# A change to a kernel

A Trainium2 kernel in raw Bass. Each change is traced through the code before it is run; then its result is given, and at the end why.

## The inputs

From the reference program:

~~~python
kernel_name = 'mk_decoder_preln_d1_seqx_r8_17dff2'
~~~

The reference program's inputs, by name, type and shape:

~~~text
x: float32 [8, 128, 512]
ctx_4096: float32 [8, 128, 512]
L0_attn_Wq: float32 [512, 4096]
L0_attn_Wk: float32 [512, 1024]
L0_attn_Wv: float32 [512, 1024]
L0_attn_Wo: float32 [4096, 512]
L0_xattn_Wq: float32 [128, 128]
L0_xattn_bq: float32 [128]
L0_xattn_Wk: float32 [128, 128]
L0_xattn_bk: float32 [128]
L0_xattn_Wv: float32 [128, 128]
L0_xattn_bv: float32 [128]
L0_xattn_proj_k: float32 [512, 32]
L0_xattn_proj_v: float32 [512, 32]
L0_xattn_Wm: float32 [128, 128]
L0_xattn_bm: float32 [128]
L0_ffn_A_w: float32 [512, 512]
L0_ffn_B_w: float32 [512, 512]
L0_ffn_Wq_w: float32 [16, 512]
L0_ffn_keys: float32 [64, 16]
~~~

## The kernel

This version passes the check below. Parts that the changes do not touch are left out, as marked.

~~~python
import concourse.bass as bass
import numpy as np
from concourse import mybir
from contextlib import ExitStack
F32 = mybir.dt.float32
F32R = mybir.dt.float32r
BF16 = mybir.dt.bfloat16
ALU = mybir.AluOpType
ACT = mybir.ActivationFunctionType
AX = mybir.AxisListType
P = 128
B = 8
HID = 512
C = HID // P
KVH = 8
GRP = 4
H = KVH * GRP
D = 128
WIN = 64
BLK = 32
NB = P // BLK
SPAN = WIN + BLK
LW = [BLK * (i + 1) for i in range(NB)]
LO = [sum(LW[:i]) for i in range(NB)]
LT = sum(LW)
HALF = B // 2
N = KVH * B
NQ = N // HALF
VR = 3
THETA = 10000.0
GATE_NORM = 16.0
EPS = 1e-5
BIG = 1e30
XH, XK = 16, 32
XD = P // XH
XJ = XH * XK // P
NT = HID // P
E_NUM, RANK, TOP_K, RDIM = 64, 8, 16, 16
SCALING = 2.0
K_ID, K_COS, K_SIN, K_MS, K_ML = 0, P, 2 * P, 3 * P, 3 * P + NB * SPAN
K_AB = K_ML + HID
K_ALL = K_AB + P + LT
# ... lines 43 to 69 left out
XG = XH // XJ
R_HM, R_GM = 0, XH
R_WQ = R_GM + XG
R_WK, R_WV, R_WM, R_B = R_WQ + P, R_WQ + 2 * P, R_WQ + 3 * P, R_WQ + 4 * P
R_ALL = R_B + 4
BY_HEAD = np.arange(P).reshape(XD, XH).T.reshape(P)
def head_masks():
    head = np.arange(P)[:, None] // XD
    return np.concatenate([head == np.arange(XH)[None, :], head % XG == np.arange(XG)[None, :]], 1).astype(np.float32)
# ... lines 79 to 93 left out
UNITS = weight_units()
SLOTS = 4
NUMBER = {u[:3]: i for i, u in enumerate(UNITS)}
LOADS = [2 if u[0] == "kv" else 1 for u in UNITS]
def landed(u):
    return 16 * sum(LOADS[v] for v in range(u % SLOTS, u + 1, SLOTS))
def units_at(n):
    return [i for i, u in enumerate(UNITS) if u[3] == n]
BASE = 16512
KB = 1024
# ... lines 104 to 106 left out
def program(nc, ctx, x, consts, small, ctxT, proj, keysT, Wr, Wq, Wk, Wv, Wo, AT, BT, out):
    sem = lambda n: ctx.enter_context(nc.semaphore(n))
    at = lambda n, s, o, d=F32: nc.alloc_sbuf_tensor_at(n, s, d, offset=BASE + o)
    taken = [0]
    def sb(name, shape, dtype=F32):
        size = int(np.prod(shape[1:])) * (2 if dtype == BF16 else 4)
        place = taken[0]
        taken[0] += -(-size // 32) * 32
        assert BASE + taken[0] <= 229344, (name, taken[0])
        return at(name, shape, place, dtype)
# ... lines 117 to 131 left out
    xs = sb("xs", [P, B, HID])
# ... lines 133 to 158 left out
    router = sb("router", [P, C, E_NUM])
# ... lines 160 to 182 left out
    mv3 = sb("mv3", [P, 2])
    ve3 = sb("ve3", [P, 1])
    ln3 = sb("ln3", [P, 1])
    y3 = sb("y3", [P, 1])
    nta3 = sb("nta3", [P, 1])
    ntb3 = sb("ntb3", [P, 1])
    rs3 = sb("rs3", [P, 1])
    xmx = sb("xmx", [P, 2, XH])
    xsm = sb("xsm", [P, 2, XH])
    xrz = sb("xrz", [P, 2, XH])
    top = sb("top", [P, 8])
# ... lines 194 to 196 left out
    grz = sb("grz", [P, 1])
# ... lines 198 to 201 left out
    gt = sb("gt", [P, E_NUM])
    hms = sb("hms", [P, XH])
    kvb = sb("kvb", [P, 2, XK])
    WQ, WOH = 32 * KB, 64 * KB
    FIN = 148 * KB
# ... lines 207 to 220 left out
    h3 = at("h3", [P, HID], WOH + 6 * KB)
    vbT = at("vbT", [P, 2, P], WOH + 8 * KB)
    h3T = at("h3T", [P, C, P], WOH + 12 * KB)
    zg = at("zg", [P, HID], WOH + 14 * KB)
    zs = at("zs", [P, HID], WOH + 16 * KB)
    fs = at("fs", [P, HID], WOH + 18 * KB)
    h3T_hi, h3T_lo, zgT_hi, zgT_lo = (at(n, [P, C, P], 96 * KB + 2 * KB * i, F32R)
                                      for i, n in enumerate(("h3T_hi", "h3T_lo", "zgT_hi", "zgT_lo")))
    fin = at("fin", [P, 2, HID], FIN)
    ident = cst[:, K_ID:K_ID + P]
    mask_w = cst[:, K_MS:K_MS + NB * SPAN]
    mask_l = cst[:, K_ML:K_ML + HID]
    wqT, wkT, wvT, wmT = (cs[:, o:o + P] for o in (R_WQ, R_WK, R_WV, R_WM))
# ... lines 234 to 236 left out
    bank = [ctx.enter_context(nc.psum_tensor(f"bank{i}", [P, HID], F32)) for i in range(8)]
    Qp, TQ, TE, Sp, Lp, PO, Wp, Kp = bank
    h_banks = [Sp, Lp, TQ, TE]
    b_query, b_mix, b_route, b_z = Qp, PO, Kp, Wp
    b_scores, b_turned, b_f = (TQ, TE), Sp, Lp
    x_in = [sem(f"x_in{b}") for b in range(B)]
    ident_in = sem("ident_in")
    consts_in = sem("consts_in")
# ... lines 245 to 343 left out
    xsub_ok = sem("xsub_ok")
# ... lines 345 to 354 left out
    moments3 = sem("moments3")
    ve3_ok = sem("ve3_ok")
    ln3_ok = sem("ln3_ok")
    y3_ok = sem("y3_ok")
    newton3 = sem("newton3")
    h3_ok = sem("h3_ok")
    h3T_ps = sem("h3T_ps")
    h3T_ok = sem("h3T_ok")
    h3T_lo_ok = sem("h3T_lo_ok")
    router_ok = sem("router_ok")
    rs_ps = sem("rs_ps")
    sc_ok = sem("sc_ok")
# ... lines 367 to 369 left out
    gate_steps = sem("gate_steps")
    z_ps = sem("z_ps")
    zs_ok = sem("zs_ok")
    fs_ok = sem("fs_ok")
    zg_ok = sem("zg_ok")
    zT_ps = sem("zT_ps")
    zT_ok = sem("zT_ok")
    zT_lo_ok = sem("zT_lo_ok")
    f_ps = sem("f_ps")
    fin_ok = sem("fin_ok")
    stored = [sem("stored0"), sem("stored1")]
    def spread(ap, n):
        return ap.unsqueeze(2).broadcast_to([ap.shape[0], ap.shape[1], n])
    def table(lo, n):
        return cst[:, lo:lo + D].unsqueeze(1).broadcast_to([P, n, D])
    def banded(to=SPAN):
        return pw[:, 0:NB * (P + BLK)].rearrange("p (i s) -> p i s", i=NB)[:, :, 0:to]
    def steps(n, lag):
        return 0 <= n - lag < N
# ... lines 389 to 393 left out
    def _(sp):
        def load(u):
            kind, k, c, _ = UNITS[u]
            if u >= SLOTS:
                sp.wait_ge(w_ok, u - SLOTS + 1)
            to = raw[:, u % SLOTS, :]
            if kind == "kv":
                to = to.rearrange("p (c d) -> p c d", c=2)
                for a, of in enumerate((Wk, Wv)):
                    rows = of[2 * c * P:(2 * c + 2) * P, k * D:(k + 1) * D]
                    sp.dma_start(to[:, :, a * D:(a + 1) * D], rows.rearrange("(c p) n -> p c n", p=P)).then_inc(raw_in[u % SLOTS], 16)
            elif kind == "o":
                sp.dma_start(to, Wo[(GRP * k + c) * P:(GRP * k + c + 1) * P, :]).then_inc(raw_in[u % SLOTS], 16)
            elif k < KVH:
                sp.dma_start(to, Wq[c * P:(c + 1) * P, k * GRP * D:(k + 1) * GRP * D]).then_inc(raw_in[u % SLOTS], 16)
            else:
                sp.dma_start(to, (AT, BT)[k - KVH][c * P:(c + 1) * P, :]).then_inc(raw_in[u % SLOTS], 16)
        for b in range(B):
            sp.dma_start(xs[:, b, :], x[b]).then_inc(x_in[b], 16)
            if b == 1:
                sp.dma_start(ident, consts[:, K_ID:K_ID + P]).then_inc(ident_in, 16)
            if b == HALF - 1:
                load(0)
                load(1)
        load(2)
        load(3)
        sp.dma_start(cst[:, K_COS:K_AB], consts[:, K_COS:K_AB]).then_inc(consts_in, 16)
        sp.dma_start(dec[:, B - 1, :], consts[:, K_AB:K_ALL]).then_inc(sums_in, 16)
        load(4)
        load(5)
        sp.dma_start(proj_sb[:, :, :], proj.rearrange("(c p) k -> p c k", p=P)).then_inc(ctx_in, 16)
        for c in range(NT):
            sp.dma_start(ctx_sb[:, c, :, :], ctxT[:, c * P:(c + 1) * P, :].rearrange("b p d -> p b d")).then_inc(ctx_in, 16)
        sp.dma_start(cs[:, :], small).then_inc(small_in, 16)
        sp.dma_start(wr[:, :], Wr).then_inc(router_in, 16)
        sp.dma_start(keys[:, :], keysT).then_inc(router_in, 16)
        for u in range(6, len(UNITS)):
            load(u)
        for b in range(B):
            sp.wait_ge(fin_ok, b + 1)
            sp.dma_start(out[b], fin[:, b % 2, :]).then_inc(stored[b % 2], 16)
        for done in stored:
            sp.wait_ge(done, 16 * B // 2)
    @block.tensor
    def _(pe):
        def of_token(b):
            return [[t[:, c, b * P:(b + 1) * P] for c in range(C)] for t in (hT_hi, hT_lo)]
# ... lines 441 to 580 left out
        def query(b):
            pe.wait_ge(h2_ok, b + 1)
            if b >= 2:
                pe.wait_ge(vbT_ok, b - 1)
            elif b == 1:
                pe.wait_ge(qx_ok, 1)
            else:
                pe.wait_ge(q_ok, N)
            pe.matmul(b_query[:, :], wqT, h2[:, b % 2, :], start=True, stop=True).then_inc(qx_ps, 1)
        def xscores(b, i):
            t = NT * b + i
            pe.wait_ge(qx_ok, b + 1)
            pe.wait_ge(kbd_ok, b + 1)
            if t == 0:
                pe.wait_ge(qrT_ok, N)
            if t == 1:
                pe.wait_ge(qdT_ok, N)
            if t >= 2:
                pe.wait_ge(xsub_ok, t - 1)
            pe.matmul(b_scores[t % 2][:, :], qx[:, b % 2, i * P:(i + 1) * P],
                      kbd[:, b % 2, :, :].rearrange("p h k -> p (h k)"), start=True, stop=True).then_inc(xs_ps, 1)
# ... lines 602 to 669 left out
        def xtranspose(t):
            pe.wait_ge(xn_ok, t + 1)
            if t:
                pe.wait_ge(xt_ok, t)
            else:
                pe.wait_ge(ssub_ok, N)
            for j in range(XJ):
                mm = pe.transpose(b_turned[:, j * P:(j + 1) * P],
                                  ex[:, t % 3, :, :].rearrange("p h k -> p (h k)")[:, j * P:(j + 1) * P], ident)
            mm.then_inc(xt_ps, 1)
        def vtranspose(b):
            pe.wait_ge(vbd_ok, b + 1)
            pe.wait_ge(qx_ok, min(b + 2, B))
            pe.transpose(b_query[:, 0:P], vbd[:, :, :].rearrange("p h k -> p (h k)"), ident).then_inc(vbT_ps, 1)
        def xmix(b):
            pe.wait_ge(xt_ok, NT * b + NT)
            pe.wait_ge(vbT_ok, b + 1)
            if b:
                pe.wait_ge(x2_ok, b)
            else:
                pe.wait_ge(ob_ok, N)
            for j in range(XJ):
                own = slice(j * P // XJ, (j + 1) * P // XJ)
                mm = pe.matmul(b_mix[own, :], vbT[:, b % 2, own], pxT[:, b % 2, j, :], start=True, stop=True)
            mm.then_inc(xv_ps, 1)
        def xout(b):
            pe.wait_ge(xo_ok, b + 1)
            pe.matmul(b_mix[:, :], wmT, xo[:, :], start=True, stop=True).then_inc(wm_ps, 1)
        def tokens(b):
            pe.wait_ge(h3_ok, b + 1)
            if b:
                pe.wait_ge(sc_ok, b)
            else:
                pe.wait_ge(dec_ok, N)
            for c in range(C):
                mm = pe.transpose(b_route[:, c * P:(c + 1) * P], h3[:, c * P:(c + 1) * P], ident)
            mm.then_inc(h3T_ps, 1)
        def router_scores(b):
            pe.wait_ge(h3T_ok, b + 1)
            for c in range(C):
                mm = pe.matmul(b_route[:, 0:E_NUM], h3T[:, c, :], router[:, c, :], start=(c == 0), stop=(c == C - 1))
            mm.then_inc(rs_ps, 1)
        def high_part(to, hi, a):
            for c in range(C):
                pe.matmul(to[:, :], hi[:, c, :], wq_hi[a][:, c, :], start=(c == 0), stop=False)
        def low_parts(to, hi, lo, a):
            for c in range(C):
                pe.matmul(to[:, :], hi[:, c, :], wq_lo[a][:, c, :], start=False, stop=False)
            for c in range(C):
                mm = pe.matmul(to[:, :], lo[:, c, :], wq_hi[a][:, c, :], start=False, stop=(c == C - 1))
            return mm
        def begin_down(b):
            if b:
                pe.wait_ge(zT_lo_ok, b)
            else:
                pe.wait_ge(w_ok, NUMBER["q", KVH, C - 1] + 1)
                pe.wait_ge(x1_ok, N)
            pe.wait_ge(h3T_ok, b + 1)
            high_part(b_z, h3T_hi, 0)
        def end_down(b):
            pe.wait_ge(h3T_lo_ok, b + 1)
            low_parts(b_z, h3T_hi, h3T_lo, 0).then_inc(z_ps, 1)
        def turn(b):
            pe.wait_ge(zg_ok, b + 1)
            for c in range(C):
                mm = pe.transpose(b_z[:, c * P:(c + 1) * P], zg[:, c * P:(c + 1) * P], ident)
            mm.then_inc(zT_ps, 1)
        def begin_up(b):
            if b:
                pe.wait_ge(fs_ok, b)
            else:
                pe.wait_ge(lin_ok, N)
                pe.wait_ge(bt_ok, C)
            pe.wait_ge(zT_ok, b + 1)
            high_part(b_f, zgT_hi, 1)
        def end_up(b):
            pe.wait_ge(zT_lo_ok, b + 1)
            low_parts(b_f, zgT_hi, zgT_lo, 1).then_inc(f_ps, 1)
        for s in range(B + 3):
            fa, fb = s - 2, s - 3
            attends, mixes, routes, leaves = s < B, 1 <= s <= B, 0 <= fa < B, 0 <= fb
            if 1 <= s < B:
                xscores(s, 0)
            if mixes:
                xtranspose(NT * s - 2)
            if leaves:
                end_down(fb)
            if 1 <= s < B - 1:
                query(s + 1)
            if 1 <= s < B:
                xscores(s, 1)
            if mixes:
                xtranspose(NT * s - 1)
            if routes:
                tokens(fa)
            if leaves:
                turn(fb)
            if attends:
                vtranspose(s)
            if mixes:
                xmix(s - 1)
            if attends:
                xscores(s, 2)
                xtranspose(NT * s)
            if routes:
                router_scores(fa)
            if mixes:
                xout(s - 1)
            if leaves:
                begin_up(fb)
            if attends:
                xscores(s, 3)
                xtranspose(NT * s + 1)
            if leaves:
                end_up(fb)
            if routes:
                begin_down(fa)
    @block.scalar
    def _(act):
        act.preload_act_table_set("natural_log_exp_and_others")
        def rsqrt(g):
            of = slice(g * HALF, (g + 1) * HALF)
            act.wait_ge(var_ok, g + 1)
            act.activation(lnv[:, of], veps[:, of], ACT.Ln).then_inc(lnv_ok, 1)
            act.wait_ge(lnv_ok, g + 1)
            act.activation(rstd[:, of], lnv[:, of], ACT.Exp, scale=-0.5).then_inc(std_ok, 1)
        def hi_h(b):
            act.wait_ge(hT_ps, b + 1)
            act.activation(hT_hi[:, :, b * P:(b + 1) * P], h_banks[b % 4][:, :].rearrange("p (c t) -> p c t", c=C),
                           ACT.Copy).then_inc(hT_ok, 1)
        def hi(u):
            kind, k, c, _ = UNITS[u]
            act.wait_ge(raw_in[u % SLOTS], landed(u))
            source = raw[:, u % SLOTS, :]
            if kind == "kv":
                if k >= 1:
                    act.wait_ge(kv_ps, 4 * k)
                act.activation(wkv_hi[:, 2 * c:2 * c + 2, :], source.rearrange("p (c d) -> p c d", c=2), ACT.Copy).then_inc(hi_ok, 1)
            elif kind == "o":
                if k >= 2:
                    act.wait_ge(w_ps, B * (k - 1))
                if k == 1:
                    act.wait_ge(hT_ps, B)
                    act.wait_ge(router_ok, 1)
                act.activation(wo_hi[k % 2][:, c, :], source, ACT.Copy).then_inc(hi_ok, 1)
            else:
                if k >= 2:
                    act.wait_ge(q_ps, B * (k - 1))
                if k == 1:
                    act.wait_ge(cp_ps, 1)
                act.activation(wq_hi[k % 2][:, c, :], source, ACT.Copy).then_inc(hi_ok, 1)
# ... lines 821 to 903 left out
        def rsqrt2(g):
            of = slice(g * HALF, (g + 1) * HALF)
            act.wait_ge(ve2_ok, g + 1)
            act.activation(ln2[:, of], ve2[:, of], ACT.Ln).then_inc(ln2_ok, 1)
            act.wait_ge(ln2_ok, g + 1)
            act.activation(y2[:, of], ln2[:, of], ACT.Exp, scale=-0.5).then_inc(y2_ok, 1)
        def copy_query(b):
            act.wait_ge(qx_ps, b + 1)
            if b >= 2:
                act.wait_ge(xs_ps, NT * (b - 1))
            act.activation(qx[:, b % 2, :], b_query[:, :], ACT.Identity, bias=bq).then_inc(qx_ok, 1)
        def xexp(t):
            act.wait_ge(xsub_ok, t + 1)
            act.activation(ex[:, t % 3, :, :], ex[:, t % 3, :, :], ACT.Exp).then_inc(xexp_ok, 1)
# ... lines 918 to 1008 left out
            if n == N + 2:
                xexp(1)
        rsqrt2(1)
        def rsqrt3(b):
            act.wait_ge(ve3_ok, b + 1)
            act.activation(ln3[:, :], ve3[:, :], ACT.Ln).then_inc(ln3_ok, 1)
            act.wait_ge(ln3_ok, b + 1)
            act.activation(y3[:, :], ln3[:, :], ACT.Exp, scale=-0.5).then_inc(y3_ok, 1)
        def copy_xt(b, i):
            t = NT * b + i
            act.wait_ge(xt_ps, t + 1)
            if b >= 2:
                act.wait_ge(xv_ps, b - 1)
            act.activation(pxT[:, b % 2, :, i * P:(i + 1) * P], b_turned[:, :].rearrange("p (j n) -> p j n", j=XJ),
                           ACT.Copy).then_inc(xt_ok, 1)
        def copy_vT(b):
            act.wait_ge(vbT_ps, b + 1)
            if b >= 2:
                act.wait_ge(xv_ps, b - 1)
            act.activation(vbT[:, b % 2, :], b_query[:, 0:P], ACT.Copy).then_inc(vbT_ok, 1)
        def copy_mix(b):
            act.wait_ge(xv_ps, b + 1)
            if b:
                act.wait_ge(wm_ps, b)
            act.activation(xo[:, :], b_mix[:, :], ACT.Copy).then_inc(xo_ok, 1)
        def copy_h3T(b):
            act.wait_ge(h3T_ps, b + 1)
            if b:
                act.wait_ge(z_ps, b)
                act.wait_ge(h3T_lo_ok, b)
            turned = b_route[:, :].rearrange("p (c t) -> p c t", c=C)
            act.activation(h3T_hi[:, :, :], turned, ACT.Copy)
            act.activation(h3T[:, :, :], turned, ACT.Copy).then_inc(h3T_ok, 1)
        def copy_router_scores(b):
            act.wait_ge(rs_ps, b + 1)
            if b:
                act.wait_ge(marks, 4 * b - 2)
            act.activation(sc[:, :], b_route[:, 0:E_NUM], ACT.Copy).then_inc(sc_ok, 1)
        def exp_router(b):
            act.wait_ge(nt_ok, b + 1)
            if b:
                act.wait_ge(gate_steps, 3 * b - 2)
            act.activation(esc[:, :], sc[:, :], ACT.Exp, bias=ntop[:, 0:1]).then_inc(es_ok, 1)
        def copy_zT(b):
            act.wait_ge(zT_ps, b + 1)
            if b:
                act.wait_ge(f_ps, b)
            act.activation(zgT_hi[:, :, :], b_z[:, :].rearrange("p (c t) -> p c t", c=C), ACT.Copy).then_inc(zT_ok, 1)
        def copy_z(b):
            act.wait_ge(z_ps, b + 1)
            if b:
                act.wait_ge(zg_ok, b)
            act.wait_ge(gate_steps, 3 * b + 3)
            act.activation(zs[:, :], b_z[:, :], ACT.Copy, scale=grz[:, 0:1]).then_inc(zs_ok, 1)
        def copy_f(b):
            act.wait_ge(f_ps, b + 1)
            if b:
                act.wait_ge(fin_ok, b)
            act.activation(fs[:, :], b_f[:, :], ACT.Copy, scale=SCALING).then_inc(fs_ok, 1)
        for s in range(B + 4):
            fa, fb, fc = s - 2, s - 3, s - 4
            attends, mixes, routes, leaves = s < B, 1 <= s <= B, 0 <= fa < B, 0 <= fb < B
            if mixes:
                copy_xt(s - 1, 2)
            if fc >= 0:
                copy_f(fc)
            if routes:
                rsqrt3(fa)
            if 1 <= s < B:
                xexp(NT * s)
            if leaves:
                copy_z(fb)
            if 1 <= s < B - 1:
                copy_query(s + 1)
            if mixes:
                copy_xt(s - 1, 3)
            if routes:
                copy_h3T(fa)
            if leaves:
                copy_zT(fb)
            if 1 <= s < B:
                xexp(NT * s + 1)
            if attends:
                copy_vT(s)
            if mixes:
                copy_mix(s - 1)
            if attends:
                copy_xt(s, 0)
            if routes:
                copy_router_scores(fa)
            if attends:
                xexp(NT * s + 2)
            if attends:
                copy_xt(s, 1)
            if routes:
                exp_router(fa)
            if attends:
                xexp(NT * s + 3)
            if s == 0:
                for u in units_at(N):
                    hi(u)
    @block.vector
    def _(dve):
        def variances(g):
            for b in range(g * HALF, (g + 1) * HALF):
                dve.wait_ge(x_in[b], 16)
                dve.bn_stats(stats[:, b, :], xs[:, b, :]).then_inc(stats_ok, 1)
                dve.wait_ge(stats_ok, b + 1)
                dve.bn_aggr(mv[:, b, :], stats[:, b, :]).then_inc(mv_ok, 1)
            of = slice(g * HALF, (g + 1) * HALF)
            dve.wait_ge(mv_ok, HALF * g + HALF)
            dve.tensor_scalar(veps[:, of], mv[:, of, 1], EPS, None, ALU.add).then_inc(var_ok, 1)
        def normalise(g):
            of = slice(g * HALF, (g + 1) * HALF)
# ... lines 1123 to 1126 left out
            dve.wait_ge(newton_ok, 4 * g + 2)
            dve.tensor_scalar(newt[:, of], newt[:, of], -0.5, 1.5, ALU.mult, ALU.add).then_inc(newton_ok, 1)
            dve.wait_ge(newton_ok, 4 * g + 3)
            dve.tensor_tensor(rstd[:, of], rstd[:, of], newt[:, of], ALU.mult).then_inc(newton_ok, 1)
# ... lines 1131 to 1243 left out
        def newton(g):
            of = slice(g * HALF, (g + 1) * HALF)
            dve.wait_ge(y2_ok, g + 1)
            dve.tensor_tensor(nt2[:, of], y2[:, of], y2[:, of], ALU.mult).then_inc(newton2, 1)
            dve.wait_ge(newton2, 3 * g + 1)
            dve.tensor_tensor(nt2[:, of], nt2[:, of], ve2[:, of], ALU.mult).then_inc(newton2, 1)
            dve.wait_ge(newton2, 3 * g + 2)
            dve.tensor_scalar(nt2[:, of], nt2[:, of], -0.5, 1.5, ALU.mult, ALU.add).then_inc(newton2, 1)
            dve.wait_ge(newton2, 3 * g + 3)
            dve.tensor_tensor(rs2[:, of], y2[:, of], nt2[:, of], ALU.mult).then_inc(rs2_ok, 1)
        def normalise2(b):
            dve.wait_ge(rs2_ok, b // HALF + 1)
            if b == 0:
                dve.wait_ge(q_ps, N)
            if b >= 2:
                dve.wait_ge(qx_ps, b - 1)
            dve.tensor_scalar(h2[:, b % 2, :], xs[:, b, :], mv2[:, b, 0:1], rs2[:, b:b + 1], ALU.subtract,
                              ALU.mult).then_inc(h2_ok, 1)
# ... lines 1262 to 1267 left out
        def context_keys():
            dve.wait_ge(kvb_ok, 2)
            dve.wait_ge(kvx_ps, 1)
            for a in range(2):
                dve.tensor_tensor(kvx[:, a, :, :], Wp[:, a * B * XK:(a + 1) * B * XK].rearrange("p (b k) -> p b k", b=B),
                                  kvb[:, a, :].unsqueeze(1).broadcast_to([P, B, XK]), ALU.add).then_inc(kvx_ok, 1)
        def xmax(t):
            dve.wait_ge(xs_ps, t + 1)
            dve.tensor_reduce(xmx[:, t % 2, :], b_scores[t % 2][:, :].rearrange("p (h k) -> p h k", h=XH), AX.X,
                              ALU.max).then_inc(xmax_ok, 1)
            dve.wait_ge(xmax_ok, t + 1)
            if t >= 3:
                dve.wait_ge(xt_ps, t - 2)
            dve.tensor_tensor(ex[:, t % 3, :, :], b_scores[t % 2][:, :].rearrange("p (h k) -> p h k", h=XH),
                              spread(xmx[:, t % 2, :], XK), ALU.subtract).then_inc(xsub_ok, 1)
        dve.memset(krT[:, :, 0:WIN], 0.0).then_inc(pads_ok, 1)
        dve.memset(pw[:, :], 0.0).then_inc(pads_ok, 1)
        variances(0)
        normalise(0)
# ... lines 1287 to 1357 left out
        variance(1)
        def xsum(t):
            dve.wait_ge(xexp_ok, t + 1)
            dve.tensor_reduce(xsm[:, t % 2, :], ex[:, t % 3, :, :], AX.X, ALU.add).then_inc(xsum_ok, 1)
            dve.wait_ge(xsum_ok, t + 1)
            if t >= 2:
                dve.wait_ge(xn_ok, t - 1)
            dve.reciprocal(xrz[:, t % 2, :], xsm[:, t % 2, :]).then_inc(xrz_ok, 1)
        def second_residual(b):
            dve.wait_ge(wm_ps, b + 1)
            dve.scalar_tensor_tensor(out=xs[:, b, :], in0=b_mix[:, :], scalar=bm, in1=xs[:, b, :], op0=ALU.add,
                                     op1=ALU.add).then_inc(x2_ok, 1)
        def stats3(b):
            dve.wait_ge(x2_ok, b + 1)
            dve.bn_stats(st3[:, :], xs[:, b, :]).then_inc(moments3, 1)
            dve.wait_ge(moments3, 2 * b + 1)
            dve.bn_aggr(mv3[:, :], st3[:, :]).then_inc(moments3, 1)
            dve.wait_ge(moments3, 2 * b + 2)
            dve.tensor_scalar(ve3[:, :], mv3[:, 1:2], EPS, None, ALU.add).then_inc(ve3_ok, 1)
        def normalise3(b):
            dve.wait_ge(y3_ok, b + 1)
            dve.scalar_tensor_tensor(out=nta3[:, :], in0=y3[:, :], scalar=ve3[:, 0:1], in1=y3[:, :], op0=ALU.mult,
                                     op1=ALU.mult).then_inc(newton3, 1)
            dve.wait_ge(newton3, 3 * b + 1)
            dve.tensor_scalar(ntb3[:, :], nta3[:, :], -0.5, 1.5, ALU.mult, ALU.add).then_inc(newton3, 1)
            dve.wait_ge(newton3, 3 * b + 2)
            dve.tensor_tensor(rs3[:, :], y3[:, :], ntb3[:, :], ALU.mult).then_inc(newton3, 1)
            dve.wait_ge(newton3, 3 * b + 3)
            if b:
                dve.wait_ge(h3T_ps, b)
            dve.tensor_scalar(h3[:, :], xs[:, b, :], mv3[:, 0:1], rs3[:, 0:1], ALU.subtract, ALU.mult).then_inc(h3_ok, 1)
        def choose_mark(b):
            dve.wait_ge(sc_ok, b + 1)
            dve.max(top[:, :], sc[:, :]).then_inc(marks, 1)
            dve.wait_ge(marks, 4 * b + 1)
            dve.match_replace(out=sc1[:, :], in_to_replace=top[:, :], in_values=sc[:, :], imm_value=-3e38).then_inc(marks, 1)
            dve.tensor_scalar(ntop[:, :], top[:, 0:1], -1.0, None, ALU.mult).then_inc(nt_ok, 1)
            dve.wait_ge(marks, 4 * b + 2)
            dve.max(top2[:, :], sc1[:, :]).then_inc(marks, 1)
            dve.wait_ge(marks, 4 * b + 3)
            dve.match_replace(out=sc2[:, :], in_to_replace=top2[:, :], in_values=sc1[:, :],
                              imm_value=-3e38).then_inc(marks, 1)
        def choose_gate(b):
            dve.wait_ge(marks, 4 * b + 4)
            dve.wait_ge(es_ok, b + 1)
            if b:
                dve.wait_ge(zg_ok, b)
            dve.scalar_tensor_tensor(out=gt[:, :], in0=sc2[:, :], scalar=-2e38, in1=esc[:, :], op0=ALU.is_lt,
                                     op1=ALU.mult).then_inc(gate_steps, 1)
            dve.wait_ge(gate_steps, 3 * b + 1)
            dve.tensor_reduce(gsum[:, :], gt[:, :], AX.X, ALU.add).then_inc(gate_steps, 1)
            dve.wait_ge(gate_steps, 3 * b + 2)
            dve.reciprocal(grz[:, :], gsum[:, :]).then_inc(gate_steps, 1)
        def lo_zT(b):
            dve.wait_ge(zT_ok, b + 1)
            if b:
                dve.wait_ge(f_ps, b)
            dve.tensor_tensor(zgT_lo[:, :, :], b_z[:, :].rearrange("p (c t) -> p c t", c=C),
                              zgT_hi[:, :, :].bitcast(F32), ALU.subtract).then_inc(zT_lo_ok, 1)
        for s in range(B + 3):
            fa, fb = s - 2, s - 3
            attends, mixes, routes, leaves = s < B, 1 <= s <= B, 0 <= fa < B, 0 <= fb
            if leaves:
                choose_gate(fb)
            if 1 <= s < B:
                xmax(NT * s)
            if mixes:
                xsum(NT * s - 1)
            if routes:
                normalise3(fa)
            if 1 <= s < B:
                xmax(NT * s + 1)
            if attends:
                xsum(NT * s)
            if s == 0:
                newton(1)
            if s + 2 < B:
                normalise2(s + 2)
            if leaves:
                lo_zT(fb)
            if attends:
                xmax(NT * s + 2)
                xsum(NT * s + 1)
            if routes:
                choose_mark(fa)
            if attends:
                xmax(NT * s + 3)
                xsum(NT * s + 2)
            if mixes:
                second_residual(s - 1)
                stats3(s - 1)
    @block.gpsimd
    def _(pool):
        def swapped_sin(src, to, n):
            for a in range(2):
                half, other = slice(a * (D // 2), (a + 1) * (D // 2)), slice((1 - a) * (D // 2), (2 - a) * (D // 2))
                sin = cst[:, K_SIN + a * (D // 2):K_SIN + (a + 1) * (D // 2)].unsqueeze(1).broadcast_to([P, n, D // 2])
                op = pool.tensor_tensor(to[:, :, half], src[:, :, other], sin, ALU.mult)
            return op
        def rotate_q(n):
# ... lines 1458 to 1465 left out
            pool.wait_ge(qrope_b, n + 1)
            pool.tensor_tensor(qr[:, :, :], qr[:, :, :], qswap[:, :, :], ALU.add).then_inc(qrope_ok, 1)
        def normalise_q(n):
            pool.wait_ge(qrz_ok, n + 1)
            pool.tensor_tensor(eq[:, :, :], eq[:, :, :], spread(qrz[:, :], D), ALU.mult).then_inc(qnorm_ok, 1)
        def normalise_p(n):
            pool.wait_ge(srz_ok, n + 1)
            pool.tensor_tensor(banded(), banded(), spread(srz[:, :], SPAN), ALU.mult).then_inc(p_ok, 1)
        def rotate_k_cos(m):
            pool.wait_ge(kall_ok, 2 * m + 2)
# ... lines 1476 to 1494 left out
        def own_keys(b):
            if b >= 2:
                pool.wait_ge(xs_ps, NT * (b - 1))
            pool.tensor_tensor(kbd[:, b % 2, :, :], kvx[:, 0, b, :].unsqueeze(1).broadcast_to([P, XH, XK]),
                               spread(hms[:, :], XK), ALU.mult).then_inc(kbd_ok, 1)
# ... lines 1500 to 1538 left out
        def own_values(b):
            if b:
                pool.wait_ge(vbT_ps, b)
            pool.tensor_tensor(vbd[:, :, :], kvx[:, 1, b, :].unsqueeze(1).broadcast_to([P, XG, XK]),
                               spread(gmask, XK), ALU.mult).then_inc(vbd_ok, 1)
        def split_up(c):
            u = NUMBER["q", KVH + 1, c]
            pool.wait_ge(hi_ok, u + 1)
            pool.tensor_tensor(wq_lo[1][:, c, :], raw[:, u % SLOTS, :], wq_hi[1][:, c, :].bitcast(F32),
                               ALU.subtract).then_inc(bt_ok, 1)
        def lo_h3T(b):
            pool.wait_ge(h3T_ok, b + 1)
            if b:
                pool.wait_ge(z_ps, b)
            pool.tensor_tensor(h3T_lo[:, :, :], h3T[:, :, :], h3T_hi[:, :, :].bitcast(F32),
                               ALU.subtract).then_inc(h3T_lo_ok, 1)
        def xnorm(t):
            pool.wait_ge(xrz_ok, t + 1)
            pool.tensor_tensor(ex[:, t % 3, :, :], ex[:, t % 3, :, :], spread(xrz[:, t % 2, :], XK),
                               ALU.mult).then_inc(xn_ok, 1)
        def gated(b):
            pool.wait_ge(zs_ok, b + 1)
            pool.wait_ge(gate_steps, 3 * b + 1)
            if b:
                pool.wait_ge(zT_ps, b)
            pool.tensor_tensor(zg[:, :].rearrange("p (e r) -> p e r", r=RANK),
                               zs[:, :].rearrange("p (e r) -> p e r", r=RANK),
                               spread(gt[:, :], RANK), ALU.mult).then_inc(zg_ok, 1)
        def finish(b):
            pool.wait_ge(fs_ok, b + 1)
            if b >= 2:
                pool.wait_ge(stored[b % 2], 16 * (b // 2))
            pool.tensor_tensor(fin[:, b % 2, :], fs[:, :], xs[:, b, :], ALU.add).then_inc(fin_ok, 1)
        own_values(0)
        for s in range(B + 4):
            fa, fb, fc = s - 2, s - 3, s - 4
            attends, mixes, routes, leaves = s < B, 1 <= s <= B, 0 <= fa < B, 0 <= fb < B
            if mixes:
                xnorm(NT * s - 1)
            if leaves:
                gated(fb)
            if s == 1:
                split_up(0)
            if attends:
                xnorm(NT * s)
            if fc >= 0:
                finish(fc)
            if routes:
                lo_h3T(fa)
            if s == 1:
                split_up(1)
            if attends:
                xnorm(NT * s + 1)
            if s + 1 < B:
                own_keys(s + 1)
            if s == 1:
                split_up(2)
            if attends:
                xnorm(NT * s + 2)
            if s + 1 < B:
                own_values(s + 1)
            if s == 1:
                split_up(3)
def kernel(**inputs):
    import numpy as _np
    import concourse.bacc as _bacc
    from concourse import mybir as _mybir
# ... lines 1606 to 1608 left out
    X = "L0_xattn_"
# ... lines 1610 to 1624 left out
    for name, a in ins.items():
        a = _np.ascontiguousarray(a)
        arrays[f"in_{name}"] = a
        args.append(nc.dram_tensor(f"in_{name}", a.shape, _mybir.dt.from_np(a.dtype), kind="ExternalInput").ap())
    args.append(nc.dram_tensor("out_x", (B, P, HID), _mybir.dt.float32, kind="ExternalOutput").ap())
# ... lines 1630 to 1633 left out
~~~

## The check

Each version is built for the chip and then run in the instruction-level simulator with its race detector on. The run must end, and the outputs must be finite and agree with the reference within bounds. A version can fail by a data race, a semaphore race, a deadlock, NaN or inf, wrong values, a read of memory that it has not written, or a refusal by the build. The simulator fills memory that was never written with NaN and refuses most reads of bytes that still belong to an earlier tile. The race detector takes semaphore waits and drains, with what follows from them, as order. Queue order serves between TensorE's matmuls and transposes, except in the row-tile case below; on another engine it does not order a compute instruction's write after an earlier compute instruction's read, whatever the distance. It also counts as data races, when nothing orders them, two engines on one PSUM bank and 32-partition quadrant, reads included; two matmuls from different row tiles of one tiling mode into one bank and quadrant; and two Pool instructions in which different Q7 cores both read or both write the same 16 partitions, the cores being counted from each operand's start partition. A wait on an engine's compute instruction covers its earlier compute instructions. Most reads of SBUF or PSUM bytes last written under another tensor's name are refused, padding included.

## Change 1, to the kernel above

~~~diff
--- before.py
+++ after.py
@@ -187,6 +187,10 @@
     nta3 = sb("nta3", [P, 1])
     ntb3 = sb("ntb3", [P, 1])
     rs3 = sb("rs3", [P, 1])
+    nm3 = sb("nm3", [P, 1])
+    ntc3 = sb("ntc3", [P, 1])
+    shift3 = sb("shift3", [P, 1])
+    c15 = sb("c15", [P, 1])
     xmx = sb("xmx", [P, 2, XH])
     xsm = sb("xsm", [P, 2, XH])
     xrz = sb("xrz", [P, 2, XH])
@@ -227,6 +231,14 @@
     h3T_hi, h3T_lo, zgT_hi, zgT_lo = (at(n, [P, C, P], 96 * KB + 2 * KB * i, F32R)
                                       for i, n in enumerate(("h3T_hi", "h3T_lo", "zgT_hi", "zgT_lo")))
     fin = at("fin", [P, 2, HID], FIN)
+    h3T_end = at("h3T_end", [P, C, P], WOH + 20 * KB)
+    h3T_hi_end, h3T_lo_end, zgT_hi_end, zgT_lo_end = (
+        at(n, [P, C, P], WOH + (22 + 2 * i) * KB, F32R)
+        for i, n in enumerate(("h3T_hi_end", "h3T_lo_end", "zgT_hi_end", "zgT_lo_end")))
+    END = B - 1
+    h3T_of = [h3T] * END + [h3T_end]
+    h3T_hi_of, h3T_lo_of = [h3T_hi] * END + [h3T_hi_end], [h3T_lo] * END + [h3T_lo_end]
+    zgT_hi_of, zgT_lo_of = [zgT_hi] * END + [zgT_hi_end], [zgT_lo] * END + [zgT_lo_end]
     ident = cst[:, K_ID:K_ID + P]
     mask_w = cst[:, K_MS:K_MS + NB * SPAN]
     mask_l = cst[:, K_ML:K_ML + HID]
@@ -238,7 +250,8 @@
     Qp, TQ, TE, Sp, Lp, PO, Wp, Kp = bank
     h_banks = [Sp, Lp, TQ, TE]
     b_query, b_mix, b_route, b_z = Qp, PO, Kp, Wp
-    b_scores, b_turned, b_f = (TQ, TE), Sp, Lp
+    b_scores, b_turned = (TQ, TE), Sp
+    z_of, f_of = [b_z] * END + [TQ], [Lp] * END + [TE]
     x_in = [sem(f"x_in{b}") for b in range(B)]
     ident_in = sem("ident_in")
     consts_in = sem("consts_in")
@@ -356,7 +369,11 @@
     ve3_ok = sem("ve3_ok")
     ln3_ok = sem("ln3_ok")
     y3_ok = sem("y3_ok")
-    newton3 = sem("newton3")
+    norm3 = sem("norm3")
+    c15_ok = sem("c15_ok")
+    h3T_lo_end_ok = sem("h3T_lo_end_ok")
+    zg_end_ok = sem("zg_end_ok")
+    fin_end_ok = sem("fin_end_ok")
     h3_ok = sem("h3_ok")
     h3T_ps = sem("h3T_ps")
     h3T_ok = sem("h3T_ok")
@@ -430,7 +447,10 @@
         for u in range(6, len(UNITS)):
             load(u)
         for b in range(B):
-            sp.wait_ge(fin_ok, b + 1)
+            if b < END:
+                sp.wait_ge(fin_ok, b + 1)
+            else:
+                sp.wait_ge(fin_end_ok, 1)
             sp.dma_start(out[b], fin[:, b % 2, :]).then_inc(stored[b % 2], 16)
         for done in stored:
             sp.wait_ge(done, 16 * B // 2)
@@ -707,7 +727,7 @@
         def router_scores(b):
             pe.wait_ge(h3T_ok, b + 1)
             for c in range(C):
-                mm = pe.matmul(b_route[:, 0:E_NUM], h3T[:, c, :], router[:, c, :], start=(c == 0), stop=(c == C - 1))
+                mm = pe.matmul(b_route[:, 0:E_NUM], h3T_of[b][:, c, :], router[:, c, :], start=(c == 0), stop=(c == C - 1))
             mm.then_inc(rs_ps, 1)
         def high_part(to, hi, a):
             for c in range(C):
@@ -719,71 +739,97 @@
                 mm = pe.matmul(to[:, :], lo[:, c, :], wq_hi[a][:, c, :], start=False, stop=(c == C - 1))
             return mm
         def begin_down(b):
-            if b:
+            if b == END:
+                pe.wait_ge(xsub_ok, NT * B - 1)
+            elif b:
                 pe.wait_ge(zT_lo_ok, b)
             else:
                 pe.wait_ge(w_ok, NUMBER["q", KVH, C - 1] + 1)
                 pe.wait_ge(x1_ok, N)
             pe.wait_ge(h3T_ok, b + 1)
-            high_part(b_z, h3T_hi, 0)
+            high_part(z_of[b], h3T_hi_of[b], 0)
         def end_down(b):
-            pe.wait_ge(h3T_lo_ok, b + 1)
-            low_parts(b_z, h3T_hi, h3T_lo, 0).then_inc(z_ps, 1)
+            if b < END:
+                pe.wait_ge(h3T_lo_ok, b + 1)
+            else:
+                pe.wait_ge(h3T_lo_end_ok, 1)
+            low_parts(z_of[b], h3T_hi_of[b], h3T_lo_of[b], 0).then_inc(z_ps, 1)
         def turn(b):
-            pe.wait_ge(zg_ok, b + 1)
+            if b < END:
+                pe.wait_ge(zg_ok, b + 1)
+            else:
+                pe.wait_ge(zg_end_ok, 1)
             for c in range(C):
-                mm = pe.transpose(b_z[:, c * P:(c + 1) * P], zg[:, c * P:(c + 1) * P], ident)
+                mm = pe.transpose(z_of[b][:, c * P:(c + 1) * P], zg[:, c * P:(c + 1) * P], ident)
             mm.then_inc(zT_ps, 1)
         def begin_up(b):
-            if b:
+            if b == END:
+                pe.wait_ge(xsub_ok, NT * B)
+            elif b:
                 pe.wait_ge(fs_ok, b)
             else:
                 pe.wait_ge(lin_ok, N)
                 pe.wait_ge(bt_ok, C)
             pe.wait_ge(zT_ok, b + 1)
-            high_part(b_f, zgT_hi, 1)
+            high_part(f_of[b], zgT_hi_of[b], 1)
         def end_up(b):
             pe.wait_ge(zT_lo_ok, b + 1)
-            low_parts(b_f, zgT_hi, zgT_lo, 1).then_inc(f_ps, 1)
-        for s in range(B + 3):
+            low_parts(f_of[b], zgT_hi_of[b], zgT_lo_of[b], 1).then_inc(f_ps, 1)
+        for s in range(B):
             fa, fb = s - 2, s - 3
-            attends, mixes, routes, leaves = s < B, 1 <= s <= B, 0 <= fa < B, 0 <= fb
-            if 1 <= s < B:
+            if s:
                 xscores(s, 0)
-            if mixes:
                 xtranspose(NT * s - 2)
-            if leaves:
+            if fb >= 0:
                 end_down(fb)
-            if 1 <= s < B - 1:
+            if 1 <= s < END:
                 query(s + 1)
-            if 1 <= s < B:
+            if s:
                 xscores(s, 1)
-            if mixes:
                 xtranspose(NT * s - 1)
-            if routes:
+            if fa >= 0:
                 tokens(fa)
-            if leaves:
+            if fb >= 0:
                 turn(fb)
-            if attends:
-                vtranspose(s)
-            if mixes:
+            vtranspose(s)
+            if s:
                 xmix(s - 1)
-            if attends:
-                xscores(s, 2)
-                xtranspose(NT * s)
-            if routes:
+            xscores(s, 2)
+            xtranspose(NT * s)
+            if fa >= 0:
                 router_scores(fa)
-            if mixes:
+            if s:
                 xout(s - 1)
-            if leaves:
+            if fb >= 0:
                 begin_up(fb)
-            if attends:
-                xscores(s, 3)
-                xtranspose(NT * s + 1)
-            if leaves:
+            xscores(s, 3)
+            xtranspose(NT * s + 1)
+            if fb >= 0:
                 end_up(fb)
-            if routes:
+            if fa >= 0:
                 begin_down(fa)
+        xtranspose(NT * B - 2)
+        end_down(END - 2)
+        xtranspose(NT * B - 1)
+        tokens(END - 1)
+        turn(END - 2)
+        xmix(END)
+        router_scores(END - 1)
+        xout(END)
+        begin_up(END - 2)
+        end_up(END - 2)
+        begin_down(END - 1)
+        tokens(END)
+        end_down(END - 1)
+        router_scores(END)
+        begin_down(END)
+        end_down(END)
+        turn(END - 1)
+        turn(END)
+        begin_up(END - 1)
+        end_up(END - 1)
+        begin_up(END)
+        end_up(END)
     @block.scalar
     def _(act):
         act.preload_act_table_set("natural_log_exp_and_others")
@@ -1009,11 +1055,25 @@
             if n == N + 2:
                 xexp(1)
         rsqrt2(1)
-        def rsqrt3(b):
+        def normalise3(b):
             act.wait_ge(ve3_ok, b + 1)
-            act.activation(ln3[:, :], ve3[:, :], ACT.Ln).then_inc(ln3_ok, 1)
-            act.wait_ge(ln3_ok, b + 1)
-            act.activation(y3[:, :], ln3[:, :], ACT.Exp, scale=-0.5).then_inc(y3_ok, 1)
+            act.activation(ln3[:, :], ve3[:, :], ACT.Ln).then_inc(norm3, 1)
+            act.wait_ge(norm3, 7 * b + 1)
+            act.activation(y3[:, :], ln3[:, :], ACT.Exp, scale=-0.5).then_inc(norm3, 1)
+            act.wait_ge(norm3, 7 * b + 2)
+            act.activation(nta3[:, :], y3[:, :], ACT.Copy, scale=ve3[:, 0:1]).then_inc(norm3, 1)
+            act.wait_ge(norm3, 7 * b + 3)
+            act.activation(ntb3[:, :], nta3[:, :], ACT.Copy, scale=y3[:, 0:1]).then_inc(norm3, 1)
+            act.wait_ge(norm3, 7 * b + 4)
+            act.activation(ntc3[:, :], ntb3[:, :], ACT.Identity, scale=-0.5, bias=c15[:, 0:1]).then_inc(norm3, 1)
+            act.wait_ge(norm3, 7 * b + 5)
+            act.activation(rs3[:, :], y3[:, :], ACT.Copy, scale=ntc3[:, 0:1]).then_inc(norm3, 1)
+            act.wait_ge(norm3, 7 * b + 6)
+            act.activation(shift3[:, :], nm3[:, :], ACT.Copy, scale=rs3[:, 0:1]).then_inc(norm3, 1)
+            act.wait_ge(norm3, 7 * b + 7)
+            if b:
+                act.wait_ge(h3T_ps, b)
+            act.activation(h3[:, :], xs[:, b, :], ACT.Identity, scale=rs3[:, 0:1], bias=shift3[:, 0:1]).then_inc(h3_ok, 1)
         def copy_xt(b, i):
             t = NT * b + i
             act.wait_ge(xt_ps, t + 1)
@@ -1033,12 +1093,12 @@
             act.activation(xo[:, :], b_mix[:, :], ACT.Copy).then_inc(xo_ok, 1)
         def copy_h3T(b):
             act.wait_ge(h3T_ps, b + 1)
-            if b:
+            if 0 < b < END:
                 act.wait_ge(z_ps, b)
                 act.wait_ge(h3T_lo_ok, b)
             turned = b_route[:, :].rearrange("p (c t) -> p c t", c=C)
-            act.activation(h3T_hi[:, :, :], turned, ACT.Copy)
-            act.activation(h3T[:, :, :], turned, ACT.Copy).then_inc(h3T_ok, 1)
+            act.activation(h3T_hi_of[b][:, :, :], turned, ACT.Copy)
+            act.activation(h3T_of[b][:, :, :], turned, ACT.Copy).then_inc(h3T_ok, 1)
         def copy_router_scores(b):
             act.wait_ge(rs_ps, b + 1)
             if b:
@@ -1051,9 +1111,9 @@
             act.activation(esc[:, :], sc[:, :], ACT.Exp, bias=ntop[:, 0:1]).then_inc(es_ok, 1)
         def copy_zT(b):
             act.wait_ge(zT_ps, b + 1)
-            if b:
+            if 0 < b < END:
                 act.wait_ge(f_ps, b)
-            act.activation(zgT_hi[:, :, :], b_z[:, :].rearrange("p (c t) -> p c t", c=C), ACT.Copy).then_inc(zT_ok, 1)
+            act.activation(zgT_hi_of[b][:, :, :], z_of[b][:, :].rearrange("p (c t) -> p c t", c=C), ACT.Copy).then_inc(zT_ok, 1)
         def copy_z(b):
             act.wait_ge(z_ps, b + 1)
             if b:
@@ -1064,49 +1124,62 @@
             act.wait_ge(f_ps, b + 1)
             if b:
                 act.wait_ge(fin_ok, b)
-            act.activation(fs[:, :], b_f[:, :], ACT.Copy, scale=SCALING).then_inc(fs_ok, 1)
-        for s in range(B + 4):
+            act.activation(fs[:, :], f_of[b][:, :], ACT.Copy, scale=SCALING).then_inc(fs_ok, 1)
+        for s in range(B):
             fa, fb, fc = s - 2, s - 3, s - 4
-            attends, mixes, routes, leaves = s < B, 1 <= s <= B, 0 <= fa < B, 0 <= fb < B
-            if mixes:
+            if s:
                 copy_xt(s - 1, 2)
             if fc >= 0:
                 copy_f(fc)
-            if routes:
-                rsqrt3(fa)
-            if 1 <= s < B:
+            if fa >= 0:
+                normalise3(fa)
+            if s:
                 xexp(NT * s)
-            if leaves:
+            if fb >= 0:
                 copy_z(fb)
-            if 1 <= s < B - 1:
+            if 1 <= s < END:
                 copy_query(s + 1)
-            if mixes:
+            if s:
                 copy_xt(s - 1, 3)
-            if routes:
+            if fa >= 0:
                 copy_h3T(fa)
-            if leaves:
+            if fb >= 0:
                 copy_zT(fb)
-            if 1 <= s < B:
+            if s:
                 xexp(NT * s + 1)
-            if attends:
-                copy_vT(s)
-            if mixes:
+            copy_vT(s)
+            if s:
                 copy_mix(s - 1)
-            if attends:
-                copy_xt(s, 0)
-            if routes:
+            copy_xt(s, 0)
+            if fa >= 0:
                 copy_router_scores(fa)
-            if attends:
-                xexp(NT * s + 2)
-            if attends:
-                copy_xt(s, 1)
-            if routes:
+            xexp(NT * s + 2)
+            copy_xt(s, 1)
+            if fa >= 0:
                 exp_router(fa)
-            if attends:
-                xexp(NT * s + 3)
+            xexp(NT * s + 3)
             if s == 0:
                 for u in units_at(N):
                     hi(u)
+        copy_xt(END, 2)
+        copy_f(END - 3)
+        normalise3(END - 1)
+        copy_z(END - 2)
+        copy_xt(END, 3)
+        copy_h3T(END - 1)
+        copy_mix(END)
+        copy_zT(END - 2)
+        copy_router_scores(END - 1)
+        normalise3(END)
+        exp_router(END - 1)
+        copy_f(END - 2)
+        copy_h3T(END)
+        copy_z(END - 1)
+        copy_router_scores(END)
+        exp_router(END)
+        copy_zT(END - 1)
+        copy_zT(END)
+        copy_f(END - 1)
     @block.vector
     def _(dve):
         def variances(g):
@@ -1280,6 +1353,7 @@
                 dve.wait_ge(xt_ps, t - 2)
             dve.tensor_tensor(ex[:, t % 3, :, :], b_scores[t % 2][:, :].rearrange("p (h k) -> p h k", h=XH),
                               spread(xmx[:, t % 2, :], XK), ALU.subtract).then_inc(xsub_ok, 1)
+        dve.memset(c15[:, :], 1.5).then_inc(c15_ok, 1)
         dve.memset(krT[:, :, 0:WIN], 0.0).then_inc(pads_ok, 1)
         dve.memset(pw[:, :], 0.0).then_inc(pads_ok, 1)
         variances(0)
@@ -1370,22 +1444,14 @@
         def stats3(b):
             dve.wait_ge(x2_ok, b + 1)
             dve.bn_stats(st3[:, :], xs[:, b, :]).then_inc(moments3, 1)
-            dve.wait_ge(moments3, 2 * b + 1)
+            dve.wait_ge(moments3, 3 * b + 1)
             dve.bn_aggr(mv3[:, :], st3[:, :]).then_inc(moments3, 1)
-            dve.wait_ge(moments3, 2 * b + 2)
+            dve.wait_ge(moments3, 3 * b + 2)
+            if b:
+                dve.wait_ge(norm3, 7 * b)
+            dve.tensor_scalar(nm3[:, :], mv3[:, 0:1], -1.0, None, ALU.mult).then_inc(moments3, 1)
+            dve.wait_ge(moments3, 3 * b + 3)
             dve.tensor_scalar(ve3[:, :], mv3[:, 1:2], EPS, None, ALU.add).then_inc(ve3_ok, 1)
-        def normalise3(b):
-            dve.wait_ge(y3_ok, b + 1)
-            dve.scalar_tensor_tensor(out=nta3[:, :], in0=y3[:, :], scalar=ve3[:, 0:1], in1=y3[:, :], op0=ALU.mult,
-                                     op1=ALU.mult).then_inc(newton3, 1)
-            dve.wait_ge(newton3, 3 * b + 1)
-            dve.tensor_scalar(ntb3[:, :], nta3[:, :], -0.5, 1.5, ALU.mult, ALU.add).then_inc(newton3, 1)
-            dve.wait_ge(newton3, 3 * b + 2)
-            dve.tensor_tensor(rs3[:, :], y3[:, :], ntb3[:, :], ALU.mult).then_inc(newton3, 1)
-            dve.wait_ge(newton3, 3 * b + 3)
-            if b:
-                dve.wait_ge(h3T_ps, b)
-            dve.tensor_scalar(h3[:, :], xs[:, b, :], mv3[:, 0:1], rs3[:, 0:1], ALU.subtract, ALU.mult).then_inc(h3_ok, 1)
         def choose_mark(b):
             dve.wait_ge(sc_ok, b + 1)
             dve.max(top[:, :], sc[:, :]).then_inc(marks, 1)
@@ -1410,42 +1476,65 @@
             dve.reciprocal(grz[:, :], gsum[:, :]).then_inc(gate_steps, 1)
         def lo_zT(b):
             dve.wait_ge(zT_ok, b + 1)
-            if b:
+            if 0 < b < END:
                 dve.wait_ge(f_ps, b)
-            dve.tensor_tensor(zgT_lo[:, :, :], b_z[:, :].rearrange("p (c t) -> p c t", c=C),
-                              zgT_hi[:, :, :].bitcast(F32), ALU.subtract).then_inc(zT_lo_ok, 1)
-        for s in range(B + 3):
+            dve.tensor_tensor(zgT_lo_of[b][:, :, :], z_of[b][:, :].rearrange("p (c t) -> p c t", c=C),
+                              zgT_hi_of[b][:, :, :].bitcast(F32), ALU.subtract).then_inc(zT_lo_ok, 1)
+        def lo_h3T_end():
+            dve.wait_ge(h3T_ok, B)
+            dve.tensor_tensor(h3T_lo_end[:, :, :], h3T_end[:, :, :], h3T_hi_end[:, :, :].bitcast(F32),
+                              ALU.subtract).then_inc(h3T_lo_end_ok, 1)
+        def gated_end():
+            dve.wait_ge(z_ps, B)
+            dve.wait_ge(gate_steps, 3 * B)
+            dve.wait_ge(zT_ps, END)
+            dve.scalar_tensor_tensor(out=zg[:, :].rearrange("p (e r) -> p e r", r=RANK),
+                                     in0=z_of[END][:, :].rearrange("p (e r) -> p e r", r=RANK), scalar=grz[:, 0:1],
+                                     in1=spread(gt[:, :], RANK), op0=ALU.mult, op1=ALU.mult).then_inc(zg_end_ok, 1)
+        def finish_end():
+            dve.wait_ge(f_ps, B)
+            dve.wait_ge(stored[END % 2], 16 * (END // 2))
+            dve.scalar_tensor_tensor(out=fin[:, END % 2, :], in0=f_of[END][:, :], scalar=SCALING, in1=xs[:, END, :],
+                                     op0=ALU.mult, op1=ALU.add).then_inc(fin_end_ok, 1)
+        for s in range(B):
             fa, fb = s - 2, s - 3
-            attends, mixes, routes, leaves = s < B, 1 <= s <= B, 0 <= fa < B, 0 <= fb
-            if leaves:
+            if fb >= 0:
                 choose_gate(fb)
-            if 1 <= s < B:
+            if s:
                 xmax(NT * s)
-            if mixes:
                 xsum(NT * s - 1)
-            if routes:
-                normalise3(fa)
-            if 1 <= s < B:
+            if s:
                 xmax(NT * s + 1)
-            if attends:
-                xsum(NT * s)
+            xsum(NT * s)
             if s == 0:
                 newton(1)
             if s + 2 < B:
                 normalise2(s + 2)
-            if leaves:
+            if fb >= 0:
                 lo_zT(fb)
-            if attends:
-                xmax(NT * s + 2)
-                xsum(NT * s + 1)
-            if routes:
+            xmax(NT * s + 2)
+            xsum(NT * s + 1)
+            if fa >= 0:
                 choose_mark(fa)
-            if attends:
-                xmax(NT * s + 3)
-                xsum(NT * s + 2)
-            if mixes:
+            xmax(NT * s + 3)
+            xsum(NT * s + 2)
+            if s:
                 second_residual(s - 1)
                 stats3(s - 1)
+        choose_gate(END - 2)
+        xsum(NT * B - 1)
+        lo_zT(END - 2)
+        second_residual(END)
+        stats3(END)
+        choose_mark(END - 1)
+        choose_gate(END - 1)
+        lo_h3T_end()
+        choose_mark(END)
+        choose_gate(END)
+        gated_end()
+        lo_zT(END - 1)
+        lo_zT(END)
+        finish_end()
     @block.gpsimd
     def _(pool):
         def swapped_sin(src, to, n):
@@ -1570,35 +1659,38 @@
                 pool.wait_ge(stored[b % 2], 16 * (b // 2))
             pool.tensor_tensor(fin[:, b % 2, :], fs[:, :], xs[:, b, :], ALU.add).then_inc(fin_ok, 1)
         own_values(0)
-        for s in range(B + 4):
+        for s in range(B):
             fa, fb, fc = s - 2, s - 3, s - 4
-            attends, mixes, routes, leaves = s < B, 1 <= s <= B, 0 <= fa < B, 0 <= fb < B
-            if mixes:
+            if s:
                 xnorm(NT * s - 1)
-            if leaves:
+            if fb >= 0:
                 gated(fb)
             if s == 1:
                 split_up(0)
-            if attends:
-                xnorm(NT * s)
+            xnorm(NT * s)
             if fc >= 0:
                 finish(fc)
-            if routes:
+            if fa >= 0:
                 lo_h3T(fa)
             if s == 1:
                 split_up(1)
-            if attends:
-                xnorm(NT * s + 1)
+            xnorm(NT * s + 1)
             if s + 1 < B:
                 own_keys(s + 1)
             if s == 1:
                 split_up(2)
-            if attends:
-                xnorm(NT * s + 2)
+            xnorm(NT * s + 2)
             if s + 1 < B:
                 own_values(s + 1)
             if s == 1:
                 split_up(3)
+        xnorm(NT * B - 1)
+        gated(END - 2)
+        finish(END - 3)
+        lo_h3T(END - 1)
+        finish(END - 2)
+        gated(END - 1)
+        finish(END - 1)
 def kernel(**inputs):
     import numpy as _np
     import concourse.bacc as _bacc
~~~

### Trace

1. Diff in order.
   - Four [P,1] tiles are added: nm3, ntc3, shift3, c15.
   - h3T_end goes at WOH+20 KB, and four F32R `_end` tiles at WOH+22, 24, 26 and 28 KB. END = 7, and the `_of` lists pick the `_end` tile for b=7.
   - z_of[7] = TQ and f_of[7] = TE; the others stay on Wp and Lp.
   - Semaphores: newton3 becomes norm3, and c15_ok, h3T_lo_end_ok, zg_end_ok and fin_end_ok are new.
   - SP waits fin_end_ok for b=7.
   - PE: waits for b=7, loop cut to s<8, tail unrolled.
   - ScalarE: normalise3 moves here as eight activations; tail unrolled.
   - VectorE: c15 memset, nm3 in stats3 (moments3 now three per b), lo_h3T_end, gated_end, finish_end, tail unrolled.
   - Pool: tail unrolled.

2. c15: nobody waits c15_ok. Is the ScalarE read unordered? The memset is an early VectorE instruction. ScalarE first does `act.wait_ge(ve3_ok, b + 1)`, whose increment is on a later VectorE compute instruction, and a wait on an engine's compute instruction covers its earlier compute instructions. Ordered.

3. stats3. b=0: bn_stats makes moments3 1, bn_aggr 2, nm3 3, then ve3; b=1 waits 4, 5, 6; b=7 waits 22, 23, 24. Can bn_aggr(b) overwrite mv3 while ve3(b-1) reads it, now that VectorE no longer waits y3_ok? The wait on moments3 3b+1 is met by bn_stats(b), which follows that read. Closed. nm3 and ve3 overwrite tiles that ScalarE reads: `dve.wait_ge(norm3, 7 * b)` stands before both, after nta3's and shift3's increments of b-1.

4. normalise3 on ScalarE. norm3 for b=0 runs 1..7, for b=3 22..28, for b=7 50..56, and each consumer waits for its producer. Value: y·ve, y²·ve, −0.5·that+1.5, rs=y·ntc, shift=−mean·rs, h3=x·rs+shift; the same formula. Rewriting rs3 and shift3 while h3(b-1) still reads them: the wait 7b+1 is met by ln3(b), issued after h3(b-1). h3 itself waits h3T_ps b. xs[:,b] comes from second_residual, which precedes ve3 on VectorE. Copy with a pointer scale is already used by copy_z and Identity with a pointer bias by copy_query; ACTIVATE takes both as [P,1] pointers, as the Trainium skill's ScalarE page says.

5. Could the norm3 wait close a cycle in the loop? At s, stats3(s-1) needs normalise3(s-2). That waits ve3_ok s-1 from the previous VectorE trip and h3T_ps s-2 from tokens(s-3), one PE trip earlier. For s=7: ve3_ok 6, h3T_ps 5. No cycle.

6. Tail, first half.
   - PE xtranspose(30) needs xn_ok 31, from Pool's s=7 trip.
   - end_down(5) needs h3T_lo_ok 6, also s=7; z_ps becomes 6.
   - VectorE choose_gate(5) needs marks 24, es_ok 6, zg_ok 5, all from s=7.
   - ScalarE: copy_f(4) has f_ps 5 and fin_ok 4; normalise3(6) has ve3_ok 7 and h3T_ps 6; copy_z(5) has z_ps 6 and gate_steps 18.
   - xsum(31), xnorm(31), xtranspose(31), copy_xt(7,3) follow. tokens(6) has h3_ok 7 and sc_ok 6, then copy_h3T(6).
   - turn(5) needs zg_ok 6, from Pool gated(5). xmix(7) needs xt_ok 32 and x2_ok 7. copy_mix(7), xout(7), second_residual(7) and stats3(7) (norm3 49) follow.

7. Tail, second half.
   - copy_router_scores(6) has rs_ps 7 and marks 24 ≥ 22. normalise3(7) needs ve3_ok 8; exp_router(6) needs nt_ok 7 from choose_mark(6).
   - begin_up(5) and end_up(5) give f_ps 6; copy_f(5) needs fin_ok 5 from finish(4).
   - tokens(7) needs h3_ok 8 and sc_ok 7. end_down(6) needs h3T_lo_ok 7 from lo_h3T(6). z_ps is 7.
   - copy_h3T(7) gives h3T_ok 8; lo_h3T_end comes after choose_gate(6), whose es_ok 7 precedes copy_h3T(7). end_down(7) gives z_ps 8.
   - choose_gate(7) needs zg_ok 7: gated(6) follows finish(5), whose fs_ok 6 comes from copy_f(5). Met.
   - turn(6) gives zT_ps 7, gated_end runs, turn(7) gives 8; copy_zT(6), copy_zT(7), lo_zT(6), lo_zT(7), f_ps 7 and 8. finish(6) and finish_end follow. Every wait has its supplier earlier.

8. Reordered single-buffered tiles. sc: copy_router_scores(7) overwrites what exp_router(6) reads; rs_ps 8 follows h3T_ok 8, issued on ScalarE after exp_router(6). VectorE reads of sc end by marks 26. ntop: choose_mark(7) waits sc_ok 8, also after exp_router(6). sc2: choose_gate(6) waited gate_steps 19 after reading it. esc: exp_router(7) waits gate_steps 19. grz and gt for b=6: choose_gate(7) waits zg_ok 7, behind gated(6), behind zs_ok 7. All ordered.

9. Banks. TQ last held scores t=30; `pe.wait_ge(xsub_ok, NT * B - 1)` is 31, so that read ended. TE held t=31; the wait is 32. gated_end reads TQ after z_ps 8, and turn(7) writes it after zg_end_ok; copy_zT(7) then lo_zT(7) through zT_ok 8. Wp: begin_down(6) waits zT_lo_ok 6, and turn(6) comes after copy_z(6) by zg_ok 7. Lp: begin_up(6) waits fs_ok 6. Kp: tokens(7) waits sc_ok 7, and router_scores(7) waits h3T_ok 8. Open groups on Wp and transposes on Kp sit in different banks, so no has_written bits are cleared across them.

10. gated_end: one PSUM tensor in, [P,64,8] shapes agree, (z·grz)·gt as before. It overwrites zg after zT_ps 7, so turn(6) has read it. finish_end: stored[1] ≥ 48 means out[1], out[3] and out[5] have landed; out[7] is not yet issued. fin_ok reaches 7 for SP's b=6; b=7 uses fin_end_ok.

11. `_end` tiles: 20..30 KB above WOH, below the 96 KB tiles. Is each byte written first under its name? copy_h3T(7) fills h3T_hi_end and h3T_end, lo_h3T_end fills the low part, copy_zT(7) and lo_zT(7) the rest, each before its matmuls. Earlier users of this range through PE are ordered by h3T_ps 8. Some address lines (207 to 220) are left out, so a live tile there cannot be excluded; no printed line shows one. The sb growth is 128 bytes, with the total not formable. The full semaphore count is likewise left out.

12. Skipping `z_ps`/`h3T_lo_ok` waits in copy_h3T(7), and f_ps in copy_zT(7) and lo_zT(7), is safe because the targets are the separate tiles; lo_h3T(6) still reads h3T and h3T_hi untouched.

13. Weighing: no fault found. The riskiest new access is PE writing TQ for b=7, closed by the xsub_ok 31 wait; next is the mv3 rewrite, closed by moments3 3b+1. The remaining doubt is the hidden placement in the WOH region. The forecast is a pass.

Verdict before the run: it passes the check (chance of passing: 86 in 100).

### Result

The version passed the check. It also gave the right result on a Trainium2 chip.

## Why change 1 passed

A near version failed with a data race:

~~~text
PsumBankConflict: PSUM bank conflict (core 0): DVE READ(bank7) and the earlier Activation READ(bank7) both use PSUM bank 7, partitions 0-31, and nothing orders them: the earlier instruction is Activation instruction #1123 and engine DVE is only synchronized with Activation instructions through #1122.
Prior Instruction I-9034 : ACT Activation out=[dt.float32@h3T_end_164_set:[[512, 128], [1, 512]]] in=[dt.float32@bank7_set:[[512, 128], [1, 512]], 0, 1, 0] func=ActivationFunctionType.Copy  update:S[h3T_ok]++1
[cut]
~~~

From that version to this one:

~~~diff
--- before.py
+++ after.py
@@ -378,5 +378,4 @@
     h3T_ps = sem("h3T_ps")
     h3T_ok = sem("h3T_ok")
-    h3T_hi_ok = sem("h3T_hi_ok")
     h3T_lo_ok = sem("h3T_lo_ok")
     router_ok = sem("router_ok")
@@ -1099,5 +1098,5 @@
                 act.wait_ge(h3T_lo_ok, b)
             turned = b_route[:, :].rearrange("p (c t) -> p c t", c=C)
-            act.activation(h3T_hi_of[b][:, :, :], turned, ACT.Copy).then_inc(h3T_hi_ok, 1)
+            act.activation(h3T_hi_of[b][:, :, :], turned, ACT.Copy)
             act.activation(h3T_of[b][:, :, :], turned, ACT.Copy).then_inc(h3T_ok, 1)
         def copy_router_scores(b):
@@ -1483,7 +1482,7 @@
                               zgT_hi_of[b][:, :, :].bitcast(F32), ALU.subtract).then_inc(zT_lo_ok, 1)
         def lo_h3T_end():
-            dve.wait_ge(h3T_hi_ok, B)
-            dve.tensor_tensor(h3T_lo_end[:, :, :], b_route[:, :].rearrange("p (c t) -> p c t", c=C),
-                              h3T_hi_end[:, :, :].bitcast(F32), ALU.subtract).then_inc(h3T_lo_end_ok, 1)
+            dve.wait_ge(h3T_ok, B)
+            dve.tensor_tensor(h3T_lo_end[:, :, :], h3T_end[:, :, :], h3T_hi_end[:, :, :].bitcast(F32),
+                              ALU.subtract).then_inc(h3T_lo_end_ok, 1)
         def gated_end():
             dve.wait_ge(z_ps, B)
~~~

The easiest place to break was the new VectorE work for token 7 beside ScalarE's two copies out of `b_route` (Kp, bank7). `copy_h3T(7)` reads that bank twice: into `h3T_hi_end`, then into `h3T_end`. Only the second increments `h3T_ok`.

`lo_h3T_end` waits `dve.wait_ge(h3T_ok, B)`, so both copies are covered. Its operands are `h3T_end` and `h3T_hi_end`, both in SBUF, so VectorE does not touch bank7 here at all.

The near version waited `h3T_hi_ok`, incremented by the first copy, and read `b_route[:, :]` itself. The message names a DVE read of bank7 against Activation instruction #1123, the copy to `h3T_end` that updates `h3T_ok`; DVE was synchronized only through #1122. The data dependence on `h3T_hi_end` was met, yet two engines could read one bank together.

The deciding rule is in the check text and in the Trainium skill's PSUM page: different engines must not access one bank and 32-partition quadrant together, reads against reads included. That page reports wrong data from such collisions on trn2, so the near version's fault is a chip hazard too; no chip run of it is shown.

The trace in hindsight. The forecast was right. Step 7 bears on it, with the h3T_ok line; step 12 concerns only the SBUF tiles. Step 7 has `copy_h3T(7)` giving `h3T_ok` 8 before `lo_h3T_end`, but only for progress; step 9's account of Kp never says that VectorE stays off the bank while the second copy reads it. 

Step 11 rested on left-out address lines for the range above WOH, and its ordering of earlier users of that range by `h3T_ps` 8 was a guess; the simulator pass found no clash there. The unseen semaphore count and SBUF total are settled too, since the build accepted the version.

To carry over. When work on a PSUM tile is split between ScalarE and VectorE, check that the wait covers the other engine's last access to that bank and quadrant, reads included, and not just the producer of the data needed.
